# A change to a kernel

A Trainium2 kernel in Tile for eight cores. Each change is traced through the code before it is run; then its result is given, and at the end why.

## The inputs

From the reference program:

~~~python
kernel_name = 'mk_hybrid_d1_jaxref_r8_af849f'
~~~

The reference program's inputs, by name, type and shape, before any split over the cores:

~~~text
L0_attn_a_x: bfloat16 [8, 512, 128]
L0_attn_a_W_K: bfloat16 [16, 64, 128]
L0_attn_a_W_Q: bfloat16 [16, 64, 128]
L0_attn_a_W_V: bfloat16 [16, 64, 128]
L0_attn_a_W_O: bfloat16 [128, 1024]
L0_attn_b_attn_norm_w: bfloat16 [128]
L0_attn_b_Wq: bfloat16 [128, 1024]
L0_attn_b_Wk: bfloat16 [128, 1024]
L0_attn_b_Wv: bfloat16 [128, 1024]
L0_attn_b_Wo: bfloat16 [1024, 128]
L0_attn_b_attn_out_norm_w: bfloat16 [128]
L0_attn_b_mlp_norm_w: bfloat16 [128]
L0_attn_b_Wgate: bfloat16 [128, 512]
L0_attn_b_Wup: bfloat16 [128, 512]
L0_attn_b_Wdown: bfloat16 [512, 128]
L0_ffn_gamma: bfloat16 [128]
L0_ffn_beta: bfloat16 [128]
L0_ffn_Wr: bfloat16 [128, 8]
L0_ffn_br: bfloat16 [8]
L0_ffn_W1: bfloat16 [8, 128, 512]
L0_ffn_b1: bfloat16 [8, 512]
L0_ffn_W2: bfloat16 [8, 512, 128]
L0_ffn_b2: bfloat16 [8, 128]
~~~

## The kernel

This version passes the check below.

~~~python
from concourse import mybir
import concourse.bass as bass
from concourse.masks import make_identity
A = mybir.AluOpType
F = mybir.ActivationFunctionType
X = mybir.AxisListType.X
BF = mybir.dt.bfloat16
F32 = mybir.dt.float32
EPS = 1e-5
TB = {"mid": 2, "hp": 4, "big": 2, "sd": 2, "so": 2}
LIMIT = 0
def input_shard_spec():
    return {"L0_attn_a_x": (("core_a", "core_b", "hbm"), None, None)}
class K:
    def __init__(self, tc, ins, outs, s, ps):
        self.tc, self.nc, self.ins, self.outs, self.s, self.w, self.ps = tc, tc.nc, ins, outs, None, s, ps
        self.every = {}
    def load(self):
        nc, s, ins = self.nc, self.w, self.ins
        nc.scalar.preload_act_table_set("natural_log_exp_and_others")
        self.xb = s.tile([128, 4, 128], BF, name="xb")
        nc.sync.dma_start(out=self.xb[:].rearrange("p (t c) d -> p t c d", t=2), in_=ins["L0_attn_a_x"][0].rearrange("(t p c) d -> p t c d", t=2, c=2))
        self.wn = {}
        for k in "QKV":
            t = s.tile([128, 8, 128], BF, name="wn" + k)
            eng = nc.scalar if k == "K" else nc.sync
            eng.dma_start(out=t[:], in_=ins["L0_attn_a_W_" + k].rearrange("a h e -> (a h) e").rearrange("(p n) e -> p n e", n=8))
            self.wn[k] = t
        t = s.tile([128, 8, 128], BF, name="wnO")
        nc.sync.dma_start(out=t[:], in_=ins["L0_attn_a_W_O"].rearrange("e (n f) -> e n f", n=8))
        self.wn["O"] = t
        self.W1 = s.tile([128, 8, 512], BF, name="W1")
        self.W2 = s.tile([128, 8, 4, 128], BF, name="W2")
        self.b1 = s.tile([8, 512], BF, name="b1")
        self.b2 = s.tile([8, 128], BF, name="b2")
        self.Wr = s.tile([128, 8], BF, name="Wr")
        self.br = s.tile([1, 8], BF, name="br")
        nc.sync.dma_start(out=self.b1[:], in_=ins["L0_ffn_b1"][:])
        nc.sync.dma_start(out=self.b2[:], in_=ins["L0_ffn_b2"][:])
        nc.sync.dma_start(out=self.W2[:], in_=ins["L0_ffn_W2"].rearrange("e (c p) h -> p e c h", p=128))
        nc.sync.dma_start(out=self.br[:], in_=ins["L0_ffn_br"][None, :])
        vec = s.tile([128, 5], BF, name="vec")
        for i, k in enumerate(["L0_ffn_gamma", "L0_ffn_beta", "L0_attn_b_attn_norm_w", "L0_attn_b_attn_out_norm_w", "L0_attn_b_mlp_norm_w"]):
            nc.sync.dma_start(out=vec[:, i:i + 1], in_=ins[k][:, None])
        self.vecb = vec
        nc.sync.dma_start(out=self.Wr[:], in_=ins["L0_ffn_Wr"][:])
        nc.sync.dma_start(out=self.W1[:], in_=ins["L0_ffn_W1"].rearrange("e h f -> h e f"))
        self.Wb = {}
        for k in "vqk":
            t = s.tile([128, 1024], BF, name="Wb" + k)
            nc.sync.dma_start(out=t[:], in_=ins["L0_attn_b_W" + k][:])
            self.Wb[k] = t
        self.Wo = s.tile([128, 8, 128], BF, name="Wo")
        nc.sync.dma_start(out=self.Wo[:], in_=ins["L0_attn_b_Wo"][:].rearrange("(h p) d -> p h d", p=128))
        self.Wg = s.tile([128, 512], BF, name="Wg")
        self.Wu = s.tile([128, 512], BF, name="Wu")
        self.Wd = s.tile([128, 4, 128], BF, name="Wd")
        nc.sync.dma_start(out=self.Wg[:], in_=ins["L0_attn_b_Wgate"][:])
        nc.sync.dma_start(out=self.Wu[:], in_=ins["L0_attn_b_Wup"][:])
        nc.sync.dma_start(out=self.Wd[:], in_=ins["L0_attn_b_Wdown"][:].rearrange("(c p) d -> p c d", p=128))
    def consts(self):
        nc, s = self.nc, self.w
        self.idn = s.tile([128, 128], BF, name="idn")
        make_identity(nc, self.idn[:])
        self.ones = s.tile([128, 128], BF, name="ones")
        nc.vector.memset(self.ones[:], 1.0)
        self.IH = s.tile([128, 2, 128], BF, name="IH")
        self.MH = s.tile([128, 2, 128], BF, name="MH")
        nc.vector.memset(self.IH[:], 0.0)
        zero = s.tile([128, 2, 128], BF, name="zero")
        nc.vector.memset(zero[:], 0.0)
        for r in range(2):
            for q in range(2):
                nc.vector.tensor_copy(self.IH[64 * r:64 * r + 64, q, 64 * q:64 * q + 64], self.idn[64 * r:64 * r + 64, 64 * r:64 * r + 64])
            nc.gpsimd.affine_select(self.MH[64 * r:64 * r + 64], zero[64 * r:64 * r + 64], pattern=[[64, 2], [-1, 128]], compare_op=A.is_ge, fill=-1e10, base=0, channel_multiplier=1)
        self.epst = s.tile([128, 2], F32, name="epst")
        nc.vector.memset(self.epst[:, 0:1], EPS)
        self.mh = self.w.tile([128, 2], F32, name="mh")
        nc.vector.memset(self.mh[:], -0.5)
        nc.vector.memset(self.epst[:, 1:2], EPS * EPS)
        self.ut = s.tile([128, 128], BF, name="ut")
        nc.gpsimd.affine_select(self.ut[:], self.ones[:], pattern=[[1, 128]], compare_op=A.is_ge, fill=0.0, base=0, channel_multiplier=-1)
    def prep_a_T(self, k):
        nc, s, ps = self.nc, self.w, self.ps
        self.wT[k] = s.tile([128, 1024], BF, name="wT" + k)
        p = ps.tile([128, 8, 128], BF, name="wtp", tag="mid", bufs=2)
        for n in range(8):
            nc.tensor.transpose(p[:, n, :], self.wn[k][:, n, :], self.idn[:])
        return p
    def prep_a_E(self, k, p, lo, hi, eng):
        nc = self.nc
        t = self.wT[k]
        if k == "O":
            o, i = t[:, 128 * lo:128 * hi], p[:, lo:hi, :].rearrange("e n p -> e (n p)")
        else:
            o = t[:, 128 * lo:128 * hi].rearrange("e (p n) -> e n p", n=8)
            i = p[:, :, 16 * lo:16 * hi]
        (nc.scalar.copy if eng == "A" else nc.vector.tensor_copy)(o, i)
    def prep_moe_1(self):
        nc, s, ps = self.nc, self.w, self.ps
        self.vec = s.tile([128, 5], F32, name="vecf")
        nc.vector.tensor_copy(self.vec[:], self.vecb[:])
        p = ps.tile([128, 4, 8], BF, name="b1p", tag="mid", bufs=2)
        for c in range(4):
            nc.tensor.transpose(p[:, c, :], self.b1[:, 128 * c:128 * c + 128], self.idn[0:8, 0:8])
        self.b1T = s.tile([128, 4, 8], F32, name="b1T")
        nc.vector.tensor_copy(self.b1T[:], p[:])
        self.rb = s.tile([128, 4, 64], BF, name="rb")
        nc.gpsimd.memset(self.rb[:], 0.0)
        nc.vector.tensor_scalar(self.rb[:, :, ::9], self.b1T[:], 0.0, None, A.max)
        bp = ps.tile([128, 8], F32, name="brp", tag="mid", bufs=2)
        nc.tensor.matmul(bp[:], self.ones[0:1, :], self.br[:], start=True, stop=True)
        self.brB = s.tile([128, 8], F32, name="brB")
        nc.vector.tensor_copy(self.brB[:], bp[:])
        self.on8 = s.tile([8, 8], F32, name="on8")
        nc.gpsimd.memset(self.on8[:], 1.0)
    def prep_moe_2(self, ps, tag):
        nc = self.nc
        self.cp = ps.tile([8, 128], F32, name="cp", tag=tag, bufs=TB.get(tag, 1))
        for e in range(8):
            for c in range(4):
                nc.tensor.matmul(self.cp[:], self.rb[:, c, 8 * e:8 * e + 8], self.W2[:, e, c, :], start=(e == 0 and c == 0), stop=(e == 7 and c == 3))
    def prep_moe_3(self, ps, tag):
        nc, w = self.nc, self.w
        cf = w.tile([8, 128], F32, name="cf")
        nc.gpsimd.tensor_tensor(cf[:], self.rc[:], self.b2[:], A.add)
        tp = ps.tile([8, 128], F32, name="tp", tag=tag, bufs=TB.get(tag, 1))
        nc.tensor.matmul(tp[:], self.on8[:], cf[:], start=True, stop=True)
        self.dm = w.tile([8, 128], BF, name="dm")
        nc.vector.tensor_tensor(self.dm[:], tp[:], self.rc[:], A.subtract)
    def prep_b(self, step):
        nc, w, ps = self.nc, self.w, self.ps
        if step == 0:
            t = w.tile([128, 8, 128], BF, name="Wo2")
            nc.vector.tensor_scalar(t[:], self.Wo[:], self.vec[:, 3:4], None, A.mult)
            self.Wo2 = t
            self.WbT = {}
            self.M = w.tile([128, 1024], BF, name="M")
        if step < 2:
            k = "qk"[step]
            p = ps.tile([128, 8, 128], BF, name="wbp", tag="mid", bufs=2)
            for h in range(8):
                nc.tensor.transpose(p[:, h, :], self.Wb[k][:, 128 * h:128 * h + 128], self.idn[:])
            t = w.tile([128, 8, 128], BF, name="WbT" + k)
            nc.vector.tensor_copy(t[:], p[:])
            self.WbT[k] = t
        else:
            p = ps.tile([128, 4, 128], F32, name="mp", tag="mid", bufs=2)
            for n in range(4):
                h = 4 * (step - 2) + n
                nc.tensor.matmul(p[:, n, :], self.WbT["q"][:, h, :], self.WbT["k"][:, h, :], start=(n == 0), stop=(n == 3), skip_group_check=True)
            nc.vector.tensor_copy(self.M[:, 512 * (step - 2):512 * (step - 1)], p[:].rearrange("p n d -> p (n d)"))
    def ln_stats(self, x, T):
        nc, s = self.nc, self.s
        st = s.tile([128, 2, 6], F32, name="st", bufs=2)
        mv = s.tile([128, 2, 2], F32, name="mv", bufs=4)
        for c in range(2):
            nc.vector.bn_stats(st[:, c, :], x[:, 2 * T + c, :])
        for c in range(2):
            nc.vector.bn_aggr(mv[:, c, :], st[:, c, :])
        return mv
    def ln_rsqrt(self, mv, need2=True, pool=False):
        nc, s = self.nc, self.s
        r = s.tile([128, 2, 2], F32, name="r", bufs=4)
        lnv = s.tile([128, 2, 2], F32, name="lnv", bufs=4)
        for n in ((1, 0) if need2 else (1,)):
            if pool:
                if n == 1:
                    nc.vector.tensor_scalar(lnv[:, 1], mv[:, :, 1], 1.0 + EPS, EPS * EPS, A.mult, A.add)
                    nc.vector.tensor_scalar(lnv[:, 0], mv[:, :, 1], EPS, None, A.add)
                nc.gpsimd.tensor_tensor(r[:, n], lnv[:, n], self.mh[:], A.pow)
            else:
                if n == 1 and need2:
                    nc.scalar.activation(lnv[:, 1], mv[:, :, 1], F.Ln, scale=1.0 + EPS, bias=self.epst[:, 1:2])
                else:
                    nc.scalar.activation(lnv[:, n], mv[:, :, 1], F.Ln, bias=self.epst[:, 0:1])
                nc.scalar.activation(r[:, n], lnv[:, n], F.Exp, scale=-0.5)
        return r
    def ln_rows(self, x, T, mv, r):
        nc, s = self.nc, self.s
        xn = s.tile([128, 2, 128], BF, name="xn", bufs=4)
        for c in range(2):
            nc.vector.tensor_scalar(xn[:, c, :], x[:, 2 * T + c, :], mv[:, c, 0:1], r[:, 1, c:c + 1], A.subtract, A.mult)
        return mv, r, xn
    def ln_begin(self, x, T, need2=True):
        mv = self.ln_stats(x, T)
        return self.ln_rows(x, T, mv, self.ln_rsqrt(mv, need2))
    def warm(self, ps, tag, n):
        p = ps.tile([128, 2 if tag == "big" else 1, 512], F32, name="warm", tag=tag, bufs=TB.get(tag, 1))
        for i in range(n):
            self.nc.tensor.matmul(p[:, 0], self.idn[:], self.Wb["v"][:, 0:512], start=True, stop=True)
    def to_T(self, ps, tag, xn, out, scale=None, bias=None, act=False):
        nc = self.nc
        p = ps.tile([128, 2, 128], BF, name="tps", tag=tag, bufs=TB.get(tag, 1))
        for c in range(2):
            nc.tensor.transpose(p[:, c, :], xn[:, c, :], self.idn[:])
        if act:
            nc.scalar.activation(out, p[:], F.Copy, scale=scale)
        elif scale is None:
            nc.vector.tensor_copy(out, p[:])
        elif bias is None:
            nc.vector.tensor_scalar(out, p[:], scale, None, A.mult)
        else:
            nc.vector.tensor_scalar(out, p[:], scale, bias, A.mult, A.add)
    @staticmethod
    def tok(t, c):
        return t.rearrange("d (t p c) -> d t c p", t=2, c=2)[:, c // 2, c % 2, :]
    @staticmethod
    def half(t, T):
        return t[:, 256 * T:256 * T + 256].rearrange("d (p c) -> d c p", c=2)
    def attn_a(self, safe=False):
        nc, s, ps = self.nc, self.s, self.ps
        if not safe:
            self.wT = {}
            pk = self.prep_a_T("K")
            pq = self.prep_a_T("Q")
        xT = s.tile([128, 512], BF, name="xT")
        xns = [self.ln_begin(self.xb, T, need2=False)[2] for T in range(2)]
        if not safe:
            self.prep_a_E("K", pk, 0, 2, "A")
            self.prep_a_E("Q", pq, 0, 2, "A")
        for T in range(2):
            self.to_T(ps, "one" if T else "acc", xns[T], self.half(xT, T))
        if not safe:
            self.prep_a_E("K", pk, 2, 8, "A")
            self.prep_a_E("Q", pq, 2, 8, "A")
        v = s.tile([128, 4, 1024], BF, name="va")
        l = s.tile([128, 8, 4, 2], F32, name="l")
        self.l = l
        QK, SP, PP, VS, Z, ZP = {}, {}, {}, {}, {}, {}
        def vproj(hf, i):
            p = ps.tile([128, 512], F32, name="vp", tag="mid", bufs=2)
            nc.tensor.matmul(p[:], xT[:, 128 * i:128 * i + 128], self.wT["V"][:, 512 * hf:512 * hf + 512], start=True, stop=True)
            nc.vector.tensor_copy(v[:, i, 512 * hf:512 * hf + 512], p[:])
        def proj(p_):
            for k in "QK":
                p = ps.tile([128, 512], F32, name="qkp", tag="mid", bufs=2)
                nc.tensor.matmul(p[:], self.wT[k][:, 128 * p_:128 * p_ + 128], xT[:], start=True, stop=True)
                t = s.tile([128, 512], BF, name="t" + k, bufs=3)
                nc.vector.tensor_copy(t[:], p[:])
                QK[p_, k] = t
        units = {0: [(3, 0)], 1: [(2, 0), (0, 384)], 2: [(1, 0)]}
        def scores(p_, u):
            sp = ps.tile([128, 2, 512], F32, name="sp", tag="big", bufs=2)
            SP[p_, u] = sp
            for n, (i, o) in enumerate(units[u]):
                W = 128 * (i + 1)
                for h in range(2):
                    R = slice(64 * h, 64 * h + 64)
                    nc.tensor.matmul(sp[:, h, o:o + W], QK[p_, "K"][R, 128 * i:W], QK[p_, "Q"][R, 0:W], start=(n == 0), stop=False, skip_group_check=True)
            for i, o in units[u]:
                W = 128 * (i + 1)
                for q in range(2):
                    for h in range(2):
                        R = slice(64 * h, 64 * h + 64)
                        nc.tensor.matmul(sp[:, h, o + 128 * i + 64 * q:o + W], self.IH[R, q, :], self.MH[R, q, 64 * q:], start=False, stop=(q == 1), skip_group_check=True)
        def exps(p_, u):
            if u == 0:
                PP[p_] = s.tile([128, 4, 2, 512], BF, name="P", bufs=2)
            for i, o in units[u]:
                W = 128 * (i + 1)
                src = SP[p_, u][:, :, o:o + W]
                if safe:
                    nm = s.tile([128, 2, 2], F32, name="nm", bufs=2)
                    nc.vector.tensor_reduce(nm[:, 0], src, X, A.max)
                    nc.vector.tensor_scalar(nm[:, 1], nm[:, 0], -0.125, None, A.mult)
                for h in range(2):
                    bias = dict(bias=nm[:, 1, h:h + 1]) if safe else {}
                    nc.scalar.activation(PP[p_][:, i, h, 0:W], src[:, h], F.Exp, scale=0.125, accum_out=l[:, p_, i, h:h + 1], **bias)
        def vscale(p_):
            rl = s.tile([128, 4, 2], F32, name="rl", bufs=2)
            vs = s.tile([128, 4, 2, 64], BF, name="vs", bufs=2)
            vv = v[:, :, 128 * p_:128 * p_ + 128].rearrange("p c (h d) -> p c h d", h=2)
            if p_ < 7:
                nc.vector.reciprocal(rl[:], l[:, p_])
                nc.gpsimd.tensor_tensor(vs[:], vv, rl[:].unsqueeze(3).to_broadcast([128, 4, 2, 64]), A.mult)
            else:
                for i in (slice(2, 4), slice(0, 1), slice(1, 2)):
                    n = i.stop - i.start
                    nc.vector.reciprocal(rl[:, i], l[:, p_, i])
                    nc.vector.tensor_tensor(vs[:, i], vv[:, i], rl[:, i].unsqueeze(3).to_broadcast([128, n, 2, 64]), A.mult)
            VS[p_] = vs
        def pv(p_):
            if p_ < 7:
                zp = ps.tile([128, 512], F32, name="zp", tag="one", bufs=1)
            else:
                zp = ps.tile([128, 512], F32, name="zp7", tag="mid", bufs=2)
            for i in (3, 2, 0, 1):
                W = 128 * (i + 1)
                for h in range(2):
                    nc.tensor.matmul(zp[64 * h:64 * h + 64, 0:W], VS[p_][:, i, h, :], PP[p_][:, i, h, 0:W], start=(i == 3), stop=(i == 1), skip_group_check=True)
            z = s.tile([128, 512], BF, name="z", bufs=2)
            if p_ == 6:
                ZP[p_] = lambda: nc.scalar.copy(z[:], zp[:])
            elif p_ == 7:
                nc.scalar.copy(z[:, 256:512], zp[:, 256:512])
                nc.vector.tensor_copy(z[:, 0:256], zp[:, 0:256])
            else:
                nc.vector.tensor_copy(z[:], zp[:])
            Z[p_] = z
        outp = ps.tile([128, 4, 128], F32, name="outp", tag="acc", bufs=1)
        def outproj(p_):
            for c in range(4):
                nc.tensor.matmul(outp[:, c, :], self.tok(Z[p_][:], c), self.wT["O"][:, 128 * p_:128 * p_ + 128], start=(p_ == 0 and c == 0), stop=(p_ == 7 and c == 3), skip_group_check=True)
        proj(0)
        scores(0, 0)
        if not safe:
            pv_ = self.prep_a_T("V")
            self.prep_a_E("V", pv_, 0, 4, "D")
            self.prep_a_E("V", pv_, 4, 8, "D")
        for p_ in range(8):
            scores(p_, 1)
            exps(p_, 0)
            if p_ < 7:
                proj(p_ + 1)
            exps(p_, 1)
            scores(p_, 2)
            last = p_ == 7
            if last:
                self.warm(ps, "mid", 2)
            if p_ == 0:
                for i in range(4):
                    vproj(0, i)
                if not safe:
                    po = self.prep_a_T("O")
                    self.prep_a_E("O", po, 0, 8, "D")
            else:
                pv(p_ - 1)
            if p_ < 7:
                scores(p_ + 1, 0)
            exps(p_, 2)
            if p_ == 7:
                ZP[6]()
            vscale(p_)
            if 0 < p_ < 7:
                outproj(p_ - 1)
            if p_ < 4:
                vproj(1, p_)
            if p_ == 2 and not safe:
                self.prep_moe_1()
            if 3 <= p_ < 7 and not safe:
                self.prep_b(p_ - 3)
        self.warm(ps, "mid", 3)
        pv(7)
        outproj(6)
        self.warm(ps, "big", 1)
        outproj(7)
        if not safe:
            self.prep_moe_2(ps, "mid")
        x1 = s.tile([128, 4, 128], F32, name="x1")
        def add(T):
            C = slice(2 * T, 2 * T + 2)
            nc.vector.tensor_tensor(x1[:, C, :], outp[:, C, :], self.xb[:, C, :], A.add)
        add(0)
        mv0 = self.ln_stats(x1, 0)
        add(1)
        r0 = self.ln_rsqrt(mv0)
        ln0 = self.ln_rows(x1, 0, mv0, r0)
        if not safe:
            self.rc = self.w.tile([8, 128], F32, name="rc")
            nc.scalar.copy(self.rc[:], self.cp[:])
        mv1 = self.ln_stats(x1, 1)
        r1 = self.ln_rsqrt(mv1)
        ln = [ln0, lambda: self.ln_rows(x1, 1, mv1, r1)]
        return x1, ln
    def moe(self, ps, x, out, hooks):
        nc, s = self.nc, self.s
        xT = s.tile([128, 4, 128], BF, name="xTm")
        y = s.tile([128, 4, 128], F32, name="y")
        w = s.tile([128, 4, 8], F32, name="w")
        lp = ps.tile([128, 4, 8], F32, name="lp", tag="lp")
        ab = s.tile([128, 2, 4], F32, name="ab")
        ex_mk = {}
        def enter(T, ln):
            mv, r, xn = ln
            C = slice(2 * T, 2 * T + 2)
            self.to_T(ps, "misc", xn, xT[:, C, :], self.vec[:, 0:1], self.vec[:, 1:2])
            nc.gpsimd.tensor_scalar(ab[:, 0, C], r[:, 0, :], 1.0, None, A.add)
            nc.gpsimd.tensor_tensor(ab[:, 1, C], mv[:, :, 0], r[:, 0, :], A.mult)
            for c in range(2 * T, 2 * T + 2):
                nc.gpsimd.tensor_scalar(y[:, c, :], x[:, c, :], ab[:, 0, c:c + 1], ab[:, 1, c:c + 1], A.mult, A.subtract)
        def route1(T):
            C = slice(2 * T, 2 * T + 2)
            for c in range(2 * T, 2 * T + 2):
                nc.tensor.matmul(lp[:, c, :], xT[:, c, :], self.Wr[:], start=(c == 0), stop=True, skip_group_check=True)
            B = [128, 2, 8]
            lg = s.tile(B, F32, name="lg", bufs=2)
            nc.vector.tensor_tensor(lg[:], lp[:, C, :], self.brB[:].unsqueeze(1).to_broadcast(B), A.add)
            m8 = s.tile(B, F32, name="m8", bufs=2)
            for c in range(2):
                nc.vector.max(m8[:, c, :], lg[:, c, :])
            sh = s.tile(B, F32, name="sh", bufs=2)
            nc.vector.tensor_tensor(sh[:], lg[:], m8[:, :, 0:1].to_broadcast(B), A.subtract)
            ex = s.tile(B, F32, name="ex", bufs=2)
            nc.scalar.activation(ex[:], sh[:], F.Exp)
            mk = s.tile(B, F32, name="mk", bufs=2)
            nc.vector.tensor_tensor(mk[:], lg[:], m8[:, :, 1:2].to_broadcast(B), A.is_ge)
            return ex, mk
        def route2(T, exmk):
            ex, mk = exmk
            B = [128, 2, 8]
            C = slice(2 * T, 2 * T + 2)
            sm = s.tile([128, 2], F32, name="sm", bufs=2)
            nc.vector.tensor_reduce(sm[:], ex[:], X, A.add)
            nc.vector.tensor_tensor(mk[:], ex[:], mk[:], A.mult)
            rs = s.tile([128, 2], F32, name="rs", bufs=2)
            nc.vector.reciprocal(rs[:], sm[:])
            nc.vector.tensor_tensor(w[:, C, :], mk[:], rs[:].unsqueeze(2).to_broadcast(B), A.mult)
        def bias_rows():
            wb = s.tile([128, 4, 8], BF, name="wb")
            nc.vector.tensor_copy(wb[:], w[:])
            wtp = ps.tile([8, 4, 128], BF, name="wtp8", tag="misc")
            for c in range(4):
                nc.tensor.transpose(wtp[:, c, :], wb[:, c, :], self.idn[:])
            wT = s.tile([8, 4, 128], BF, name="wT8")
            nc.scalar.copy(wT[:], wtp[:])
            return wT
        def bias_add(wT):
            dp = ps.tile([128, 4, 128], F32, name="dp", tag="misc")
            for c in range(4):
                nc.tensor.matmul(dp[:, c, :], wT[:, c, :], self.dm[:], start=(c == 0), stop=(c == 3), skip_group_check=True)
            nc.vector.tensor_tensor(y[:], dp[:], y[:], A.add)
        class Item:
            def __init__(it, k, e, lo, n, dve):
                it.k, it.e, it.lo, it.n, it.dve = k, e, lo, n, dve
                it.h = s.tile([128, 4, 4, 128], BF, name="hid", bufs=4)
            def w1(it, f):
                N = 128 * it.n
                pair = it.n == 2 and (f in it.dve) == (f ^ 1 in it.dve)
                if not pair or f % 2 == 0:
                    it.p = ps.tile([128, 512], F32, name="hp", tag="hp", bufs=4)
                o = 256 * (f % 2) if pair else 0
                nc.tensor.matmul(it.p[:, o:o + N], self.W1[:, it.e, 128 * f:128 * f + 128], xT[:, it.lo:it.lo + it.n, :], start=(o == 0), stop=True, skip_group_check=True)
                if not pair:
                    it.relu(f, it.p, o)
                elif f % 2 == 1:
                    it.relu(f - 1, it.p, 0)
                    it.relu(f, it.p, 256)
            def relu(it, f, p, o):
                N = 128 * it.n
                b = self.b1T[:, f, it.e:it.e + 1]
                hv = it.h[:, f, 0:it.n, :].rearrange("p c n -> p (c n)")
                if f in it.dve:
                    nc.vector.tensor_scalar(hv, p[:, o:o + N], b, 0.0, A.add, A.max)
                else:
                    nc.scalar.activation(hv, p[:, o:o + N], F.Relu, bias=b)
            def w2(it, c):
                if c == 0:
                    it.yp = ps.tile([128, 4, 128], F32, name="yp", tag="yp", bufs=2)
                for f in range(4):
                    nc.tensor.matmul(it.yp[:, c, :], it.h[:, f, c, :], self.W2[:, it.e, f, :], start=(f == 0 and c == 0), stop=(f == 3 and c == it.n - 1), skip_group_check=True)
            def acc(it, last):
                for c in range(it.n):
                    g = it.lo + c
                    o = (out[g // 2][:, g % 2, :] if isinstance(out, list) else out[:, g, :]) if last else y[:, g, :]
                    nc.vector.scalar_tensor_tensor(o, it.yp[:, c, :], w[:, g, it.e:it.e + 1], y[:, g, :], A.mult, A.add)
        spec = [(0, 0), (1, 0), (0, 2), (1, 2), (2, None), (3, None), (4, None), (5, None), (6, 0), (7, 0), (6, 2), (7, 2)]
        relus = {0: (), 10: (), 11: (2, 3)}
        items = {}
        units = [(k, f) for k in range(len(spec)) for f in range(4)]
        ptr = [0]
        def advance(n):
            while ptr[0] < min(n, len(units)):
                k, f = units[ptr[0]]
                ptr[0] += 1
                if k not in items:
                    e, lo = spec[k]
                    items[k] = Item(k, e, 0 if lo is None else lo, 4 if lo is None else 2, relus.get(k, (3,)))
                items[k].w1(f)
        def route(T, part):
            if part == 1:
                ex_mk[T] = route1(T)
            else:
                route2(T, ex_mk[T])
        def run(enter1):
            for k in range(len(spec)):
                n = 2 if spec[k][1] is not None else 4
                for c in range(n):
                    advance(4 * k + 7 + c * 4 // n if k > 0 else 8)
                    items[k].w2(c)
                if k == 0:
                    route(0, 2)
                    enter1()
                    advance(11)
                    route(1, 1)
                if k == 11 and hooks.get("late"):
                    hooks["late"]()
                items[k].acc(spec[k][0] == 7)
                if k == 1:
                    route(1, 2)
                if k == 2 and not hasattr(self, "dm"):
                    self.prep_moe_3(ps, "misc")
                if k == 3:
                    wT = bias_rows()
                if k == 4:
                    bias_add(wT)
                if k == 9:
                    advance(48)
                if k in hooks:
                    hooks[k]()
        return enter, advance, route, run
    def attn_b_begin(self, ps, ln0, lnx, hT):
        nc, s = self.nc, self.s
        self.bv = v = s.tile([128, 4, 1024], BF, name="va")
        self.gwv = gwv = s.tile([128, 1024], BF, name="gwv")
        def vproj(hf, i):
            p = ps.tile([128, 512], F32, name="vpb", tag="hp", bufs=4)
            nc.tensor.matmul(p[:], hT[:, 128 * i:128 * i + 128], self.Wb["v"][:, 512 * hf:512 * hf + 512], start=True, stop=True)
            nc.scalar.copy(v[:, i, 512 * hf:512 * hf + 512], p[:])
        def gw(hf):
            p = ps.tile([128, 512], F32, name="gwp", tag="hp", bufs=4)
            nc.tensor.matmul(p[:], G[:], self.Wb["v"][:, 512 * hf:512 * hf + 512], start=True, stop=True)
            nc.scalar.activation(gwv[:, 512 * hf:512 * hf + 512], p[:], F.Copy, scale=self.vec[:, 2:3])
        gp = ps.tile([128, 128], F32, name="gpp", tag="hp", bufs=4)
        for c in range(2):
            nc.tensor.matmul(gp[:], ln0[2][:, c, :], ln0[2][:, c, :], start=(c == 0), stop=(c == 1))
        self.G = G = s.tile([128, 128], BF, name="G")
        nc.scalar.activation(G[:], gp[:], F.Copy, scale=self.vec[:, 2:3])
        vproj(0, 0)
        ln1 = lnx()
        vproj(0, 1)
        gw(0)
        return ln1
    def attn_b(self, x, ln, hT, x1):
        nc, s, ps = self.nc, self.s, self.ps
        x0 = s.tile([128, 4, 128], F32, name="x0")
        for T in range(2):
            mv, r, xn = ln[T]
            for c in range(2):
                nc.gpsimd.tensor_scalar(x0[:, 2 * T + c, :], x[:, 2 * T + c, :], mv[:, c, 0:1], r[:, 0, c:c + 1], A.subtract, A.mult)
        gwv, v = self.gwv, self.bv
        oT = s.tile([128, 8, 512], BF, name="oT")
        rr = s.tile([128, 8, 4], F32, name="rr")
        epst = self.epst
        Q, SP, AT, SQ = {}, {}, {}, {}
        def vproj(hf, i, eng):
            p = ps.tile([128, 512], F32, name="vp", tag="mid", bufs=2)
            nc.tensor.matmul(p[:], hT[:, 128 * i:128 * i + 128], self.Wb["v"][:, 512 * hf:512 * hf + 512], start=True, stop=True)
            (nc.scalar.copy if eng == "A" else nc.vector.tensor_copy)(v[:, i, 512 * hf:512 * hf + 512], p[:])
        def gw1():
            p = ps.tile([128, 512], F32, name="gwp1", tag="mid", bufs=2)
            nc.tensor.matmul(p[:], self.G[:], self.Wb["v"][:, 512:1024], start=True, stop=True)
            nc.vector.tensor_scalar(gwv[:, 512:1024], p[:], self.vec[:, 2:3], None, A.mult)
        def proj(h):
            p = ps.tile([128, 512], F32, name="qkp", tag="mid", bufs=2)
            nc.tensor.matmul(p[:], self.M[:, 128 * h:128 * h + 128], hT[:], start=True, stop=True)
            t = s.tile([128, 512], BF, name="tQ", bufs=3)
            nc.scalar.copy(t[:], p[:])
            Q[h] = t
        def scores(h):
            d = ps.tile([128, 4, 128], F32, name="sd", tag="sd", bufs=2)
            o = ps.tile([128, 4, 128], F32, name="so", tag="so", bufs=2)
            SP[h] = d, o
            def mm(out, j, i, first):
                nc.tensor.matmul(out, hT[:, 128 * j:128 * j + 128], Q[h][:, 128 * i:128 * i + 128], start=first, stop=True, skip_group_check=True)
            for b in range(2):
                mm(o[:, b], 2 * b, 2 * b + 1, b == 0)
                mm(d[:, 2 * b], 2 * b, 2 * b, b == 0)
                mm(d[:, 2 * b + 1], 2 * b + 1, 2 * b + 1, False)
        def scores_out(h):
            at = s.tile([128, 4, 128], BF, name="at", bufs=2)
            ao = s.tile([128, 2, 128], BF, name="ao", bufs=2)
            d, o = SP[h]
            nc.scalar.copy(ao[:], o[:, 0:2])
            nc.vector.tensor_tensor(at[:], d[:], self.ut[:].unsqueeze(1).to_broadcast([128, 4, 128]), A.mult)
            AT[h] = at, ao
        def o_mm(h):
            H = slice(128 * h, 128 * h + 128)
            op = ps.tile([128, 512], F32, name="op", tag="one", bufs=1)
            at, ao = AT[h]
            nc.tensor.matmul(op[:, 256:512], gwv[:, H], Q[h][:, 256:512], start=True, stop=False, skip_group_check=True)
            for b in range(2):
                o = 256 * b
                nc.tensor.matmul(op[:, o + 128:o + 256], v[:, 2 * b, H], ao[:, b], start=False, stop=False, skip_group_check=True)
            for b in range(2):
                o = 256 * b
                nc.tensor.matmul(op[:, o:o + 128], v[:, 2 * b, H], at[:, 2 * b], start=False, stop=False, skip_group_check=True)
                nc.tensor.matmul(op[:, o + 128:o + 256], v[:, 2 * b + 1, H], at[:, 2 * b + 1], start=False, stop=(b == 1), skip_group_check=True)
            sq = s.tile([128, 512], BF, name="sq", bufs=2)
            nc.scalar.copy(oT[:, h, :], op[:])
            if h == 7:
                nc.gpsimd.tensor_tensor(sq[:, 256:512], oT[:, h, 256:512], oT[:, h, 256:512], A.mult)
                nc.vector.tensor_tensor(sq[:, 0:256], oT[:, h, 0:256], oT[:, h, 0:256], A.mult)
            else:
                nc.gpsimd.tensor_tensor(sq[:], oT[:, h, :], oT[:, h, :], A.mult)
            SQ[h] = sq
        def sumsq(h, tgt):
            for c in range(4):
                nc.tensor.matmul(tgt[:, c:c + 1], self.tok(SQ[h][:], c), self.ones[:, 0:1], start=(c == 0), stop=True, skip_group_check=True)
        def rms(h, src):
            lm = s.tile([128, 4], F32, name="lm", bufs=2)
            nc.scalar.activation(lm[:], src, F.Ln, bias=epst[:, 0:1], scale=1.0 / 128)
            nc.scalar.activation(rr[:, h, :], lm[:], F.Exp, scale=-0.5)
        Y = {}
        def y_mm(h):
            Y[h] = yp = ps.tile([128, 4, 128], F32, name="yp", tag={6: "sd", 7: "so"}.get(h, "acc"), bufs={6: 2, 7: 2}.get(h, 1))
            for c in range(4):
                nc.tensor.matmul(yp[:, c, :], self.tok(oT[:, h, :], c), self.Wo2[:, h, :], start=(c == 0), stop=(c == 3), skip_group_check=True)
        def y_add(h, C=range(4)):
            for c in C:
                nc.vector.scalar_tensor_tensor(x1[:, c, :], Y[h][:, c, :], rr[:, h, c:c + 1], (x0 if h == 0 else x1)[:, c, :], A.mult, A.add)
        proj(0)
        vproj(0, 2, "D")
        scores(0)
        vproj(0, 3, "D")
        scores_out(0)
        proj(1)
        for h in range(1, 8):
            scores(h)
            scores_out(h)
            if h < 7:
                proj(h + 1)
            o_mm(h - 1)
            if h == 1:
                gw1()
            if 1 <= h <= 4:
                vproj(1, h - 1, "D" if h < 3 else "A")
            if h >= 3:
                y_mm(h - 3)
                y_add(h - 3)
            if h >= 2:
                tgt = SP[h][1][:, 2, 0:4]
                sumsq(h - 2, tgt)
                rms(h - 2, tgt)
        o_mm(7)
        y_mm(5)
        for h in (6, 7):
            tgt = ps.tile([128, 4], F32, name="ssp", tag="mid", bufs=2)[:]
            y_mm(h)
            sumsq(h, tgt)
            rms(h, tgt)
        self.warm(ps, "mid", 6)
        for T in range(2):
            for h in (5, 6, 7):
                y_add(h, range(2 * T, 2 * T + 2))
    def mlp_moe(self, ps, x, x1, out, hooks):
        nc, s = self.nc, self.s
        xs = s.tile([128, 4, 128], F32, name="xs")
        x3 = s.tile([128, 4, 128], F32, name="x1")
        hT = s.tile([128, 4, 128], BF, name="hTm")
        mT = s.tile([128, 4, 4, 128], BF, name="mT")
        def begin(T):
            ssq = s.tile([128, 2], F32, name="ssq", bufs=2)
            junk = s.tile([128, 128], F32, name="junk", bufs=2)
            for c in range(2):
                nc.scalar.activation(junk[:], x1[:, 2 * T + c, :], F.Square, accum_out=ssq[:, c:c + 1])
            lm = s.tile([128, 2], F32, name="lm2", bufs=2)
            r2 = s.tile([128, 2], F32, name="r2", bufs=2)
            nc.scalar.activation(lm[:], ssq[:], F.Ln, bias=self.epst[:, 0:1], scale=1.0 / 128)
            nc.scalar.activation(r2[:], lm[:], F.Exp, scale=-0.5)
            xn = s.tile([128, 2, 128], BF, name="xn", bufs=4)
            for c in range(2):
                nc.vector.tensor_scalar(xn[:, c, :], x1[:, 2 * T + c, :], r2[:, c:c + 1], None, A.mult)
            nc.gpsimd.tensor_tensor(xs[:, 2 * T:2 * T + 2, :], x[:, 2 * T:2 * T + 2, :], x1[:, 2 * T:2 * T + 2, :], A.add)
            self.to_T(ps, "misc", xn, hT[:, 2 * T:2 * T + 2, :], self.vec[:, 4:5])
        enter, advance, route, run = self.moe(ps, x3, out, hooks)
        def gate(T, f):
            p = ps.tile([128, 2, 2, 128], F32, name="gp", tag="hp", bufs=4)
            R = hT[:, 2 * T:2 * T + 2, :]
            nc.tensor.matmul(p[:, 0], self.Wg[:, 128 * f:128 * f + 128], R, start=True, stop=True, skip_group_check=True)
            nc.tensor.matmul(p[:, 1], self.Wu[:, 128 * f:128 * f + 128], R, start=False, stop=True, skip_group_check=True)
            th = s.tile([128, 2, 128], BF, name="th", bufs=4)
            nc.scalar.activation(th[:], p[:, 0], F.Tanh, scale=0.5)
            u2 = s.tile([128, 2, 128], BF, name="u2", bufs=4)
            nc.scalar.activation(u2[:], p[:, 1], F.Copy, scale=0.5)
            def rest():
                g2 = s.tile([128, 2, 128], BF, name="g2", bufs=4)
                nc.vector.scalar_tensor_tensor(g2[:], th[:], 1.0, p[:, 0], A.add, A.mult)
                nc.vector.tensor_tensor(mT[:, f, 2 * T:2 * T + 2, :], g2[:], u2[:], A.mult)
            return rest
        def down(T):
            dp = ps.tile([128, 2, 128], F32, name="dpm", tag="yp", bufs=2)
            for c in range(2):
                for f in range(4):
                    nc.tensor.matmul(dp[:, c, :], mT[:, f, 2 * T + c, :], self.Wd[:, f, :], start=(f == 0 and c == 0), stop=(f == 3 and c == 1), skip_group_check=True)
            nc.vector.tensor_tensor(x3[:, 2 * T:2 * T + 2, :], dp[:], xs[:, 2 * T:2 * T + 2, :], A.add)
        begin(0)
        begin(1)
        for f in range(4):
            gate(0, f)()
        a = [gate(1, f) for f in range(2)]
        down(0)
        mv0 = self.ln_stats(x3, 0)
        r0 = self.ln_rsqrt(mv0, pool=True)
        a[0]()
        ln0 = self.ln_rows(x3, 0, mv0, r0)
        a += [gate(1, f) for f in range(2, 4)]
        nc.scalar.preload_act_table_set("natural_log_exp_and_others")
        enter(0, ln0)
        advance(4)
        a[1]()
        a[2]()
        a[3]()
        down(1)
        mv1 = self.ln_stats(x3, 1)
        route(0, 1)
        r1 = self.ln_rsqrt(mv1)
        run(lambda: enter(1, self.ln_rows(x3, 1, mv1, r1)))
    def gather(self, mine, T):
        tc, nc = self.tc, self.nc
        if T not in self.every:
            self.every[T] = self.w.tile([128, 8, 2, 128], BF, name="every%d" % T)
        every = self.every[T]
        with tc.collective(replica_groups=[list(range(8))], shared_outs=[every[:]], sems=1) as cc:
            (recv,) = cc.sems
            cc.remote_dma_broadcast_einops(every[:], mine[:], remote_sem=recv, repeat="R p c d -> S p R c d")
            cc.wait_inc(recv, 16, acquire=[every[:]])
        o = self.outs[0].rearrange("r (t p c) d -> t p r c d", t=2, c=2)[T]
        nc.sync.dma_start(out=o[:, 0:4], in_=every[:, 0:4])
        nc.scalar.dma_start(out=o[:, 4:8], in_=every[:, 4:8])
    def guard(self, ps, tag):
        tc, nc, s, w = self.tc, self.nc, self.s, self.w
        lf = self.l[:].rearrange("p a b c -> p (a b c)")
        g = s.tile([128, 2, 64], BF, name="good")
        nc.gpsimd.tensor_scalar(g[:, 0], lf, 1e-15, None, A.is_ge)
        nc.gpsimd.tensor_scalar(g[:, 1], lf, 1e15, None, A.is_le)
        nc.gpsimd.tensor_tensor(g[:, 0], g[:, 0], g[:, 1], A.mult)
        p = ps.tile([128, 64], F32, name="gdp", tag=tag, bufs=TB.get(tag, 1))
        nc.tensor.matmul(p[:], self.ones[:], g[:, 0], start=True, stop=True)
        c = w.tile([128, 1], F32, name="gcount")
        nc.vector.tensor_reduce(c[:], p[:], X, A.add)
        f = w.tile([128, 16], BF, name="gflag")
        nc.vector.tensor_scalar(f[:], c[:].to_broadcast([128, 16]), 8192.0, None, A.is_lt)
        self.flags = w.tile([128, 8, 16], BF, name="gflags")
        with tc.collective(replica_groups=[list(range(8))], shared_outs=[self.flags[:]], sems=1) as cc:
            (recv,) = cc.sems
            cc.remote_dma_broadcast_einops(self.flags[:], f[:], remote_sem=recv, repeat="R p f -> S p R f")
            cc.wait_inc(recv, 16, acquire=[self.flags[:]])
    def guard_end(self, ps, tag):
        nc, w = self.nc, self.w
        c = w.tile([1, 1], F32, name="gany")
        nc.vector.tensor_reduce(c[:], self.flags[0:1, :, 0], X, A.max)
        self.any = w.tile([1, 1], mybir.dt.int32, name="ganyi")
        nc.vector.tensor_copy(self.any[:], c[:])
    def first(self, x2, x1b, safe):
        tc, s = self.tc, self.s
        hT = s.tile([128, 512], BF, name="xT")
        with tc.psum_pool(name="pa", bufs=1) as ps:
            self.ps = ps
            x1, ln = self.attn_a(safe)
        lnb = []
        with tc.psum_pool(name="pm1", bufs=1, reuse_waits="tile") as ps:
            def hook9():
                mv = self.ln_stats(x2, 0)
                lnb.append((mv, self.ln_rsqrt(mv)))
            def hook10():
                lnb[0] = self.ln_rows(x2, 0, *lnb[0])
            def late():
                self.to_T(ps, "misc", lnb[0][2], self.half(hT, 0), self.vec[:, 2:3], act=True)
            hooks = {9: hook9, 10: hook10, "late": late}
            if not safe:
                hooks[5] = lambda: self.guard(ps, "misc")
                hooks[7] = lambda: self.guard_end(ps, "misc")
            enter, advance, route, run = self.moe(ps, x1, x2, hooks)
            enter(0, ln[0])
            advance(4)
            route(0, 1)
            run(lambda: enter(1, ln[1]()))
            lnb.append(self.attn_b_begin(ps, lnb[0], lambda: self.ln_begin(x2, 1), hT))
            self.to_T(ps, "misc", lnb[1][2], self.half(hT, 1), self.vec[:, 2:3])
        with tc.psum_pool(name="pb", bufs=1, reuse_waits="tile") as ps:
            self.ps = ps
            self.attn_b(x2, lnb, hT, x1b)
    def second(self, x2, x1b, mine):
        with self.tc.psum_pool(name="pm2", bufs=1, reuse_waits="tile") as ps:
            self.mlp_moe(ps, x2, x1b, mine, {9: lambda: self.gather(mine[0], 0)})
            self.gather(mine[1], 1)
def kernel(tc, ins, outs):
    nc = tc.nc
    with tc.sbuf_pool(name="w", bufs=1) as w:
        k = K(tc, ins, outs, w, None)
        mine = [w.tile([128, 2, 128], BF, name="mine%d" % T) for T in range(2)]
        x2 = w.tile([128, 4, 128], F32, name="x2")
        x1b = w.tile([128, 4, 128], F32, name="x1b")
        with tc.sbuf_pool(name="s", bufs=1) as s:
            k.s = s
            with tc.manual_schedule():
                k.load()
                k.consts()
                k.first(x2, x1b, False)
                k.second(x2, x1b, mine)
                n = nc.values_load(k.any[:], min_val=0, max_val=1)
        with tc.If(n > LIMIT, preferred_fallthrough_block=False):
            with tc.sbuf_pool(name="s2", bufs=1) as s:
                k.s = s
                k.first(x2, x1b, True)
                k.second(x2, x1b, mine)
~~~

## The check

Each version is built for the chip and then run in the instruction-level simulator with its race detector on. The run must end, and the outputs must be finite and agree with the reference within bounds. A version can fail by a data race, a semaphore race, a deadlock, NaN or inf, wrong values, a read of memory that it has not written, or a refusal by the build. The simulator fills memory that was never written with NaN and refuses most reads of bytes that still belong to an earlier tile. Tile gives a tile its slot at its first write; tiles of one tag take their slots in the order in which the code first writes them, while other ready work may be reordered; a deadlock over slots is found when the kernel is built. The race detector takes semaphore waits and drains, with what follows from them, as order. Queue order serves between TensorE's matmuls and transposes, except in the row-tile case below; on another engine it does not order a compute instruction's write after an earlier compute instruction's read, whatever the distance. It also counts as data races, when nothing orders them, two engines on one PSUM bank and 32-partition quadrant, reads included; two matmuls from different row tiles of one tiling mode into one bank and quadrant; and two Pool instructions in which different Q7 cores both read or both write the same 16 partitions, the cores being counted from each operand's start partition. A wait on an engine's compute instruction covers its earlier compute instructions. Most reads of SBUF or PSUM bytes last written under another tensor's name are refused, padding included.

## Change 1, to the kernel above

~~~diff
--- before.py
+++ after.py
@@ -20,15 +20,19 @@
         nc.scalar.preload_act_table_set("natural_log_exp_and_others")
         self.xb = s.tile([128, 4, 128], BF, name="xb")
         nc.sync.dma_start(out=self.xb[:].rearrange("p (t c) d -> p t c d", t=2), in_=ins["L0_attn_a_x"][0].rearrange("(t p c) d -> p t c d", t=2, c=2))
-        self.wn = {}
-        for k in "QKV":
-            t = s.tile([128, 8, 128], BF, name="wn" + k)
-            eng = nc.scalar if k == "K" else nc.sync
-            eng.dma_start(out=t[:], in_=ins["L0_attn_a_W_" + k].rearrange("a h e -> (a h) e").rearrange("(p n) e -> p n e", n=8))
-            self.wn[k] = t
-        t = s.tile([128, 8, 128], BF, name="wnO")
-        nc.sync.dma_start(out=t[:], in_=ins["L0_attn_a_W_O"].rearrange("e (n f) -> e n f", n=8))
-        self.wn["O"] = t
+        self.wT = {}
+        for k in "QKVO":
+            t = s.tile([128, 1024], BF, name="wT" + k)
+            if k == "O":
+                nc.sync.dma_start_transpose(out=t[:].rearrange("f (n e) -> f n e", n=8), in_=ins["L0_attn_a_W_O"][:])
+            else:
+                nc.sync.dma_start_transpose(out=t[:].unsqueeze(1), in_=ins["L0_attn_a_W_" + k].rearrange("a h e -> (a h) e"))
+            self.wT[k] = t
+        self.WbT = {}
+        for k in "qk":
+            t = s.tile([128, 8, 128], BF, name="WbT" + k)
+            nc.sync.dma_start_transpose(out=t[:], in_=ins["L0_attn_b_W" + k][:])
+            self.WbT[k] = t
         self.W1 = s.tile([128, 8, 512], BF, name="W1")
         self.W2 = s.tile([128, 8, 4, 128], BF, name="W2")
         self.b1 = s.tile([8, 512], BF, name="b1")
@@ -46,10 +50,9 @@
         nc.sync.dma_start(out=self.Wr[:], in_=ins["L0_ffn_Wr"][:])
         nc.sync.dma_start(out=self.W1[:], in_=ins["L0_ffn_W1"].rearrange("e h f -> h e f"))
         self.Wb = {}
-        for k in "vqk":
-            t = s.tile([128, 1024], BF, name="Wb" + k)
-            nc.sync.dma_start(out=t[:], in_=ins["L0_attn_b_W" + k][:])
-            self.Wb[k] = t
+        t = s.tile([128, 1024], BF, name="Wbv")
+        nc.sync.dma_start(out=t[:], in_=ins["L0_attn_b_Wv"][:])
+        self.Wb["v"] = t
         self.Wo = s.tile([128, 8, 128], BF, name="Wo")
         nc.sync.dma_start(out=self.Wo[:], in_=ins["L0_attn_b_Wo"][:].rearrange("(h p) d -> p h d", p=128))
         self.Wg = s.tile([128, 512], BF, name="Wg")
@@ -62,6 +65,8 @@
         nc, s = self.nc, self.w
         self.idn = s.tile([128, 128], BF, name="idn")
         make_identity(nc, self.idn[:])
+        self.zero = s.tile([128, 512], BF, name="zero512")
+        nc.vector.memset(self.zero[:], 0.0)
         self.ones = s.tile([128, 128], BF, name="ones")
         nc.vector.memset(self.ones[:], 1.0)
         self.IH = s.tile([128, 2, 128], BF, name="IH")
@@ -80,22 +85,6 @@
         nc.vector.memset(self.epst[:, 1:2], EPS * EPS)
         self.ut = s.tile([128, 128], BF, name="ut")
         nc.gpsimd.affine_select(self.ut[:], self.ones[:], pattern=[[1, 128]], compare_op=A.is_ge, fill=0.0, base=0, channel_multiplier=-1)
-    def prep_a_T(self, k):
-        nc, s, ps = self.nc, self.w, self.ps
-        self.wT[k] = s.tile([128, 1024], BF, name="wT" + k)
-        p = ps.tile([128, 8, 128], BF, name="wtp", tag="mid", bufs=2)
-        for n in range(8):
-            nc.tensor.transpose(p[:, n, :], self.wn[k][:, n, :], self.idn[:])
-        return p
-    def prep_a_E(self, k, p, lo, hi, eng):
-        nc = self.nc
-        t = self.wT[k]
-        if k == "O":
-            o, i = t[:, 128 * lo:128 * hi], p[:, lo:hi, :].rearrange("e n p -> e (n p)")
-        else:
-            o = t[:, 128 * lo:128 * hi].rearrange("e (p n) -> e n p", n=8)
-            i = p[:, :, 16 * lo:16 * hi]
-        (nc.scalar.copy if eng == "A" else nc.vector.tensor_copy)(o, i)
     def prep_moe_1(self):
         nc, s, ps = self.nc, self.w, self.ps
         self.vec = s.tile([128, 5], F32, name="vecf")
@@ -134,22 +123,12 @@
             t = w.tile([128, 8, 128], BF, name="Wo2")
             nc.vector.tensor_scalar(t[:], self.Wo[:], self.vec[:, 3:4], None, A.mult)
             self.Wo2 = t
-            self.WbT = {}
             self.M = w.tile([128, 1024], BF, name="M")
-        if step < 2:
-            k = "qk"[step]
-            p = ps.tile([128, 8, 128], BF, name="wbp", tag="mid", bufs=2)
-            for h in range(8):
-                nc.tensor.transpose(p[:, h, :], self.Wb[k][:, 128 * h:128 * h + 128], self.idn[:])
-            t = w.tile([128, 8, 128], BF, name="WbT" + k)
-            nc.vector.tensor_copy(t[:], p[:])
-            self.WbT[k] = t
-        else:
-            p = ps.tile([128, 4, 128], F32, name="mp", tag="mid", bufs=2)
-            for n in range(4):
-                h = 4 * (step - 2) + n
-                nc.tensor.matmul(p[:, n, :], self.WbT["q"][:, h, :], self.WbT["k"][:, h, :], start=(n == 0), stop=(n == 3), skip_group_check=True)
-            nc.vector.tensor_copy(self.M[:, 512 * (step - 2):512 * (step - 1)], p[:].rearrange("p n d -> p (n d)"))
+        p = ps.tile([128, 4, 128], F32, name="mp", tag="mid", bufs=2)
+        for n in range(4):
+            h = 4 * step + n
+            nc.tensor.matmul(p[:, n, :], self.WbT["q"][:, h, :], self.WbT["k"][:, h, :], start=(n == 0), stop=(n == 3), skip_group_check=True)
+        nc.vector.tensor_copy(self.M[:, 512 * step:512 * (step + 1)], p[:].rearrange("p n d -> p (n d)"))
     def ln_stats(self, x, T):
         nc, s = self.nc, self.s
         st = s.tile([128, 2, 6], F32, name="st", bufs=2)
@@ -185,10 +164,10 @@
     def ln_begin(self, x, T, need2=True):
         mv = self.ln_stats(x, T)
         return self.ln_rows(x, T, mv, self.ln_rsqrt(mv, need2))
-    def warm(self, ps, tag, n):
+    def warm(self, ps, tag, n, rhs=None):
         p = ps.tile([128, 2 if tag == "big" else 1, 512], F32, name="warm", tag=tag, bufs=TB.get(tag, 1))
         for i in range(n):
-            self.nc.tensor.matmul(p[:, 0], self.idn[:], self.Wb["v"][:, 0:512], start=True, stop=True)
+            self.nc.tensor.matmul(p[:, 0], (self.ones if rhs is not None else self.idn)[:], self.Wb["v"][:, 0:512] if rhs is None else rhs[:], start=True, stop=True)
     def to_T(self, ps, tag, xn, out, scale=None, bias=None, act=False):
         nc = self.nc
         p = ps.tile([128, 2, 128], BF, name="tps", tag=tag, bufs=TB.get(tag, 1))
@@ -210,20 +189,14 @@
         return t[:, 256 * T:256 * T + 256].rearrange("d (p c) -> d c p", c=2)
     def attn_a(self, safe=False):
         nc, s, ps = self.nc, self.s, self.ps
+        xT = s.tile([128, 512], BF, name="xT")
         if not safe:
-            self.wT = {}
-            pk = self.prep_a_T("K")
-            pq = self.prep_a_T("Q")
-        xT = s.tile([128, 512], BF, name="xT")
-        xns = [self.ln_begin(self.xb, T, need2=False)[2] for T in range(2)]
-        if not safe:
-            self.prep_a_E("K", pk, 0, 2, "A")
-            self.prep_a_E("Q", pq, 0, 2, "A")
+            self.warm(ps, "mid", 5, self.zero)
+        mv = [self.ln_stats(self.xb, T) for T in range(2)]
+        r = [self.ln_rsqrt(mv[T], need2=False) for T in range(2)]
+        xns = [self.ln_rows(self.xb, T, mv[T], r[T])[2] for T in range(2)]
         for T in range(2):
             self.to_T(ps, "one" if T else "acc", xns[T], self.half(xT, T))
-        if not safe:
-            self.prep_a_E("K", pk, 2, 8, "A")
-            self.prep_a_E("Q", pq, 2, 8, "A")
         v = s.tile([128, 4, 1024], BF, name="va")
         l = s.tile([128, 8, 4, 2], F32, name="l")
         self.l = l
@@ -237,7 +210,7 @@
                 p = ps.tile([128, 512], F32, name="qkp", tag="mid", bufs=2)
                 nc.tensor.matmul(p[:], self.wT[k][:, 128 * p_:128 * p_ + 128], xT[:], start=True, stop=True)
                 t = s.tile([128, 512], BF, name="t" + k, bufs=3)
-                nc.vector.tensor_copy(t[:], p[:])
+                (nc.scalar.copy if p_ == 0 and k == "K" else nc.vector.tensor_copy)(t[:], p[:])
                 QK[p_, k] = t
         units = {0: [(3, 0)], 1: [(2, 0), (0, 384)], 2: [(1, 0)]}
         def scores(p_, u):
@@ -256,7 +229,7 @@
                         nc.tensor.matmul(sp[:, h, o + 128 * i + 64 * q:o + W], self.IH[R, q, :], self.MH[R, q, 64 * q:], start=False, stop=(q == 1), skip_group_check=True)
         def exps(p_, u):
             if u == 0:
-                PP[p_] = s.tile([128, 4, 2, 512], BF, name="P", bufs=2)
+                PP[p_] = s.tile([128, 4, 2, 512], BF, name="P", bufs=3)
             for i, o in units[u]:
                 W = 128 * (i + 1)
                 src = SP[p_, u][:, :, o:o + W]
@@ -304,10 +277,6 @@
                 nc.tensor.matmul(outp[:, c, :], self.tok(Z[p_][:], c), self.wT["O"][:, 128 * p_:128 * p_ + 128], start=(p_ == 0 and c == 0), stop=(p_ == 7 and c == 3), skip_group_check=True)
         proj(0)
         scores(0, 0)
-        if not safe:
-            pv_ = self.prep_a_T("V")
-            self.prep_a_E("V", pv_, 0, 4, "D")
-            self.prep_a_E("V", pv_, 4, 8, "D")
         for p_ in range(8):
             scores(p_, 1)
             exps(p_, 0)
@@ -318,28 +287,26 @@
             last = p_ == 7
             if last:
                 self.warm(ps, "mid", 2)
-            if p_ == 0:
-                for i in range(4):
-                    vproj(0, i)
-                if not safe:
-                    po = self.prep_a_T("O")
-                    self.prep_a_E("O", po, 0, 8, "D")
-            else:
+            if p_ > 1:
                 pv(p_ - 1)
             if p_ < 7:
                 scores(p_ + 1, 0)
             exps(p_, 2)
             if p_ == 7:
                 ZP[6]()
-            vscale(p_)
+            for hf, i in ([(0, 3), (0, 2)], [(0, 1), (0, 0)], [(1, 3)], [(1, 2)], [(1, 1), (1, 0)], [], [], [])[p_]:
+                vproj(hf, i)
+            if p_ == 1:
+                vscale(0)
+                pv(0)
+            if p_ > 0:
+                vscale(p_)
             if 0 < p_ < 7:
                 outproj(p_ - 1)
-            if p_ < 4:
-                vproj(1, p_)
-            if p_ == 2 and not safe:
+            if p_ == 3 and not safe:
                 self.prep_moe_1()
-            if 3 <= p_ < 7 and not safe:
-                self.prep_b(p_ - 3)
+            if 5 <= p_ < 7 and not safe:
+                self.prep_b(p_ - 5)
         self.warm(ps, "mid", 3)
         pv(7)
         outproj(6)
~~~

### Trace

1. The hunks, in order.
 - `load`: the `wn` tiles go. `wT` Q, K, V, O and `WbT` q, k are filled by six `nc.sync.dma_start_transpose` calls. `Wb` keeps only "v".
 - `consts`: adds `self.zero` [128,512] BF, name "zero512", set by VectorE.
 - `prep_a_T` and `prep_a_E` go, with their "mid" PSUM tiles.
 - `prep_b`: loses its transposing steps; `h = 4 * step + n`, and the slices of `M` follow.
 - `warm`: optional `rhs`.
 - Head of `attn_a`: five warm matmuls on zeros, then stats, rsqrt and rows for both halves.
 - `proj`: the K copy of pair 0 moves to ScalarE.
 - `P`: `bufs=3`.
 - Pair loop: `vproj`, `vscale(0)`, `pv(0)`, `prep_moe_1` and `prep_b` move.

2. Layout of the transposed weights. The old path put W[row, e] at `wT[e, row]`: `o` splits its columns as `(p n)`, and the source row was 8p+n. The new one sends [1024,128] to `t[:].unsqueeze(1)`, which is [128,1,1024], so element (e,0,row) = W[row,e]. For O the old tile held f on partitions and (n,e) on columns; the new output view `f (n e) -> f n e` from [128,1024] takes W[e,128n+f] to (f,n,e). For `WbT` the old code transposed each block of 128 columns into [f,h,d]; the new output is [128,8,128] from [128,1024]. One rule, out[c, block, row] = in[row, 128*block+c], serves all three, and the shapes agree with it in each case. The body of the builder's call is not printed; the shapes raise no conflict.

3. Is a hardware transpose legal for these operands? The Trainium skill (DMA: Bandwidth & Descriptors) asks for HWDGE, a 2-byte dtype, an SBUF destination and a partition dimension that is a multiple of 16. The queue is `nc.sync`, the tiles are BF, and the plain loads of these inputs into BF tiles, on `nc.sync` and for K on `nc.scalar`, show the DRAM side is BF too, since a cast needs GpSimd. The dims are 128 and 1024. Row runs of 256 or 2048 bytes and tile sizes of 2 KiB keep the 32-byte alignment plausible.

4. Two transposing streams, or transposes beside remote writes? That page warns that two streams corrupt each other; all six calls are on one queue, SP, so there is one stream. Its second warning is about remote writes near a transpose. The kernel's remote sends are in `guard` at hook 5 and in `gather`. This core's guard flag depends on `l`, which comes from `exps`, which needs `wT` Q and K. It does not depend on `WbT` by data, but `prep_b` comes earlier on TensorE and its products precede the guard's matmul on that in-order queue, so all six transposes have landed before this core sends flags. Tile also serializes transposes against remote sends. The order of a peer's ready signals is in unseen collective code and no printed line makes them fail.

5. Who still uses the removed names? `self.wn` was read only in `prep_a_T`. `Wb["q"]` and `Wb["k"]` were read only in the old `prep_b`. `warm`, `attn_b_begin` and `attn_b` read `Wb["v"]`, still loaded. `self.wT` was created in `attn_a`; it is now made in `load`, before both calls of `first`, so the safe branch finds it in pool `w`.

6. SBUF space. Removed: four `wn` tiles of 2 KiB (8) and `Wbq`, `Wbk` of 2 KiB each (4). Added: `zero512` 1 KiB and one more `P` of 4*2*512*2 = 8 KiB. The net is -3 KiB per partition. `w` alone shrinks by 11 KiB and `s` or `s2` grows by 8, so the second branch also fits.

7. The new warm matmuls. `self.ones` [128,128] and `self.zero` [128,512] are both memset on VectorE in `consts`, before `first`. The output is [128,512] fp32, one bank of tag "mid". Five TensorE writes go to it in order and nobody reads it. The next "mid" users are the Q and K tiles of `proj(0)`, written by TensorE too. In the safe branch the call is skipped.

8. The norm head. `ln_stats` twice takes `st` slots 0, 1 of 2 and `mv` 0, 1 of 4. `ln_rsqrt(need2=False)` runs only n=1 and writes `r[:, 1]`; `ln_rows` reads `r[:, 1, c:c + 1]` and `mv[:, c, 0:1]`. No unwritten half is read. The number of tiles taken per tag is as before.

9. Is V complete before `vscale`? Pair p reads columns 128p..128p+127 of all four chunks. Trip 0 writes (0,3), (0,2); trip 1 writes (0,1), (0,0), then calls `vscale(0)`, `pv(0)`, `vscale(1)`. So half 0 is full at its first reader. Trip 2 writes (1,3), trip 3 (1,2), trip 4 (1,1), (1,0), and then `vscale(4)`, the first reader of half 1, in that same trip after them. The list has eight entries, so index 7 is valid.

10. Order of `pv` and `outproj`. Trip 1: `pv(0)` sets `Z[0]`, then `outproj(0)`. Trip 2: `pv(1)` with `VS[1]` set, `outproj(1)`. Trip 6: `pv(5)`, `outproj(5)`. Trip 7: `pv(6)`, `ZP[6]()`, then after the loop `pv(7)`, `outproj(6)`, `outproj(7)`. Each pair appears once, and `start` stays on pair 0, chunk 0.

11. Could the later `pv(0)` close a cycle over slots? In trip 1 the "big" sequence is (1,1), (1,2), (2,0); each waits for exps already emitted. TensorE then does `vproj(0,1)`, `vproj(0,0)`, whose "mid" slots are freed by earlier VectorE copies, then `pv(0)`, which waits for Pool's `vs` 0, which waits for VectorE's `rl` 0. VectorE's next item, the copy to `z`, waits for `pv(0)`. Nothing in that chain waits on a later item. `vs` of pair 2 reuses the slot of pair 0, whose reader `pv(0)` was emitted in trip 1. `P` of pair 2 has its own third slot; `P` of pair 3 takes slot 0 after `pv(0)`. "one" was freed by the `to_T` copy, and `acc` likewise before `outproj(0)`.

12. `prep_moe_1` at trip 3 writes `vec`; `prep_b` at trips 5 and 6 calls steps 0 and 1. Step 0 makes `Wo2` from `vec` and `M`; the two steps write `M[:, 0:512]` and `M[:, 512:1024]`, all eight heads. `attn_b` reads `M` later. `rb` is set before `prep_moe_2` after the loop.

13. The ScalarE copy into `tK` for pair 0: PSUM source, BF SBUF output, legal. Slot reuse by VectorE at pair 3 crosses engines, and Tile emits the waits.

14. Weighing. The riskiest new accesses are the transposed weight loads. Their layout closes on `t[:].unsqueeze(1)` and `[128, 8, 128]`, matching the old `wT` and `WbT`, and their stream on `nc.sync` alone. `vscale(4)` closes on the [(1, 1), (1, 0)] entry of trip 4. What remains is the unseen builder's handling of transposes beside collectives. The forecast is that the version passes.

Verdict before the run: it passes the check (chance of passing: 80 in 100).

### Result

The version passed the check.

## Why change 1 passed

A near version read memory that it had not written, or went out of bounds:

~~~text
concourse.bass_interp.WorkerFailure: Worker process crashed during simulation: 1 (exit code 1), 2 (exit code 1), 3 (exit code 1), 4 (exit code 1), 5 (exit code 1), 6 (exit code 1), 7 (exit code 1), 8 (exit code 1)
Worker 1 raised RuntimeError: Attempt to read data for sbuf tensor va_225 (id: 50) accessed memory that's partially uninitialized
(The other workers' errors are in this exception's `raised`, and on stderr.)
~~~

From that version to this one:

~~~diff
--- before.py
+++ after.py
@@ -295,10 +295,7 @@
             if p_ == 7:
                 ZP[6]()
-            if p_ == 0:
-                vproj(0, 3)
-                vproj(0, 2)
+            for hf, i in ([(0, 3), (0, 2)], [(0, 1), (0, 0)], [(1, 3)], [(1, 2)], [(1, 1), (1, 0)], [], [], [])[p_]:
+                vproj(hf, i)
             if p_ == 1:
-                vproj(0, 1)
-                vproj(0, 0)
                 vscale(0)
                 pv(0)
@@ -307,6 +304,4 @@
             if 0 < p_ < 7:
                 outproj(p_ - 1)
-            if 1 < p_ < 6:
-                vproj(1, 5 - p_)
             if p_ == 3 and not safe:
                 self.prep_moe_1()
~~~

The change defers the V projections while `vscale(p_)` still reads all four chunks of `v[:, :, 128 * p_:128 * p_ + 128]`. Columns 512 to 1023 come from `vproj(1, i)`, and pair 4 is their first reader (columns 512 to 639). The list entry for trip 4, `[(1, 1), (1, 0)]`, runs in `vproj(hf, i)` above `vscale(p_)`. With (1, 3) in trip 2 and (1, 2) in trip 3, all four chunks are written before that read.

The near version instead ran `vproj(1, 5 - p_)` under `if 1 < p_ < 6:`, below `vscale` and `outproj`. Trips 2 to 5 wrote chunks 3, 2, 1, 0 in that order. At `vscale(4)` only chunks 3 and 2 existed; chunk 1 came later in trip 4 and chunk 0 in trip 5, after `vscale(5)` too. That matches "partially uninitialized" on `va_225`. The message names no instruction, and `attn_b_begin` also makes a tile called "va"; but the differing lines all lie in `attn_a` and the version that passed shares the rest, so the tile is the one of `attn_a`, and `vscale(4)` is its first read of unwritten bytes.

The deciding rule is the check's: most reads of bytes not yet written are refused, this one included, and Tile orders a read only after writes that the code has already issued. The transposes on a chip: not run.

The trace in hindsight. Step 9 decided it: it walked the list by trip and found chunks (1, 1) and (1, 0) written in trip 4 "and then `vscale(4)`", exactly the order the near version lacked. Steps 2 and 3 rested partly on the unprinted body of `dma_start_transpose`, with alignment only "plausible"; the pass settles that the builder takes the operands and that the layout gives right values in the simulator. Step 4 left the peers' ready signals to unseen collective code; the pass shows no fault in the simulator, and settles nothing about transposes beside remote writes on a chip. The slot-cycle doubt of step 11 is settled, since the build succeeded.

To carry over. When producers of slices are spread over the trips of an unrolled loop, list for each trip which slices are written above the first read that spans them all, and check the trip where a new column half is first read.
